# A change to a kernel

A Trainium2 kernel in raw Bass. Each change is traced through the code before it is run; then its result is given, and at the end why.

## The inputs

From the reference program:

~~~python
kernel_name = 'mk_gnn_resnorm_d4_gnn_r64_4beec7'
~~~

The reference program's inputs, by name, type and shape:

~~~text
x: float32 [100000, 64]
src: int32 [50000]
dst: int32 [50000]
edge_attr_32: float32 [50000, 32]
L0_gnn_ws0: float32 [64, 128]
L0_gnn_wn0: float32 [64, 128]
L0_gnn_b0: float32 [128]
L0_gnn_ws1: float32 [128, 128]
L0_gnn_wn1: float32 [128, 128]
L0_gnn_b1: float32 [128]
L0_gnn_ws2: float32 [128, 64]
L0_gnn_wn2: float32 [128, 64]
L0_gnn_b2: float32 [64]
L1_gnn_W1: float32 [64, 64]
L1_gnn_b1: float32 [64]
L1_gnn_W2: float32 [64, 64]
L1_gnn_b2: float32 [64]
L2_gnn_W1: float32 [64, 64]
L2_gnn_b1: float32 [64]
L2_gnn_W2: float32 [64, 64]
L2_gnn_b2: float32 [64]
L3_gnn_mW1: float32 [160, 128]
L3_gnn_mb1: float32 [128]
L3_gnn_mW2: float32 [128, 64]
L3_gnn_mb2: float32 [64]
L3_gnn_uW1: float32 [128, 128]
L3_gnn_ub1: float32 [128]
L3_gnn_uW2: float32 [128, 64]
L3_gnn_ub2: float32 [64]
~~~

## The kernel

This version passes the check below. Parts that the changes do not touch are left out, as marked.

~~~python
import concourse.bass as bass
from concourse import mybir
from contextlib import ExitStack
F32, BF16, I32, U8 = mybir.dt.float32, mybir.dt.bfloat16, mybir.dt.int32, mybir.dt.uint8
ALU = mybir.AluOpType
ACT = mybir.ActivationFunctionType
AX = mybir.AxisListType
P = 128
NT = 16
BN = P * NT
GT = 8
ET = 8
HT = 4
D = 64
H = 128
DE = 32
EPS = 1e-5
RB = 8
RING = RB * ET
IX = 4 * ET
SKEWS = 4
# ... lines 22 to 25 left out
        self.nb = -(-nodes // BN) + 1
# ... lines 27 to 31 left out
        self.rows = self.nb * BN
# ... lines 33 to 35 left out
def build(nc, z, a, out):
    ctx = ExitStack()
    NB = z.nb
    def sb(name, shape, dt=F32):
        return ctx.enter_context(nc.sbuf_tensor(name, shape, dt))
    def dram(name, shape, dt=F32):
        return nc.dram_tensor(name, shape, dt).ap()
# ... lines 43 to 46 left out
    def kept(name):
        return f"{name}_{current[0]}" if name[0:2] == "g_" else name
    def S(name):
        if name in POOL_DMAS:
            key = kept(name)
            if key not in soft:
                soft[key] = ctx.enter_context(nc.semaphore(key))
            return soft[key]
        if name not in names:
            names[name] = sets[current[0]][len(names)]
        return names[name]
    def since(name):
        return base.get(kept(name), 0) if name in POOL_DMAS else first[0]
# ... lines 60 to 69 left out
    def now(uses):
        return uses + (1 + first[0])
    def before(uses):
        return uses + first[0]
    def landed(name, uses, dmas=1):
        return uses * (16 * dmas) + (16 * dmas + since(name))
    s1_t, n1_t = dram("s1_t", [z.rows, H]), dram("n1_t", [z.rows, H])
    s2_t, n2_t = dram("s2_t", [z.rows, D]), dram("n2_t", [z.rows, D])
    x1_t, y1_t, y2_t = (dram(n, [z.rows, D]) for n in ("x1_t", "y1_t", "y2_t"))
    x2_t, x3_t = dram("x2_t", [z.rows, D]), dram("x3_t", [z.rows, D])
    own_t = dram("own_t", [z.rows, D])
# ... lines 81 to 86 stand in the diff
    pref_d = dram("pref_d", [5, 32 * 32], I32)
    def block_of(table, m, width):
        return table[bass.ds(m * BN, BN), :].rearrange("(p j) f -> p (j f)", p=P)
    src_ix = sb("src_ix", [P, z.ix_columns], I32)
    dst_ix = sb("dst_ix", [P, z.ix_columns], I32)
    dst_f = sb("dst_f", [P, z.etiles])
    window = sb("window", [P, 3, z.wide])
    slots = sb("slots", [1, 3, z.tiles], I32)
    flag = sb("flag", [1, 4], I32)
    deg = sb("deg", [P, z.tiles])
    invdeg = sb("invdeg", [P, z.tiles])
    dis = deg
    ident = sb("ident", [P, P])
    iota = sb("iota", [P, P])
    eps_c = sb("eps_c", [P, 1])
# ... lines 102 to 110 left out
    b1r, b2r, bg2r, bi2r, bm2r, bu2r = (
        sb(n, [P, w]) for n, w in (("b1r", H), ("b2r", D), ("bg2r", D), ("bi2r", D), ("bm2r", D), ("bu2r", D)))
    ps_all = ctx.enter_context(nc.psum_tensor("ps_all", [P, 8 * 512], F32))
    ps = [ps_all[:, 512 * i:512 * (i + 1)] for i in range(8)]
    def work(name, bytes_):
        return sb(name, [P, bytes_ // 4])
    HOT = NT * P
    RING_D, RING_H = SKEWS * RING * (D + 1), RING * H
    arena = sb("arena", [P, RING_D + 2 * HOT])
    ring = arena[:, 0:RING_H]
    load_a = [work(f"load_a{u}", NT * H * 4) for u in range(2)]
    load_b = [work(f"load_b{u}", NT * D * 4) for u in range(2)]
    store_a = [work(f"store_a{u}", NT * H * 4) for u in range(2)]
    store_b = [work(f"store_b{u}", NT * H * 4) for u in range(2)]
    tmp = [[work(f"tmp{k}{q}", 2048) for q in range(2)] for k in range(2)]
# ... lines 126 to 132 stand in the diff
    def setup():
        pro = ExitStack()
        def tb(name, shape, dt=F32):
            return pro.enter_context(nc.sbuf_tensor(name, shape, dt))
        E = z.etiles
        ring_i = ring[:, :].bitcast(I32)
        used = [0]
        def part(n, dt=I32):
            v = ring_i[:, used[0]:used[0] + n]
            used[0] += n
            assert used[0] <= RING_H
            return v if dt == I32 else v.bitcast(dt)
# ... lines 145 to 159 left out
        skew = tb("skew", [P, z.wide // P], I32)
# ... lines 161 to 169 left out
        with nc.Block() as block:
            n_loads = [0]
            @block.sync
            def _(sp):
# ... lines 174 to 209 left out
                for table, k in ((win_d, 0), (skew_d, 4)):
                    sp.dma_start(table[NT:z.tiles], pref_d[k, 0:NR]).then_inc(S("tabs2"), 16)
                    sp.dma_start(table[0:NT].rearrange("(o n) -> o n", o=1), zero_i[:, 0:NT]).then_inc(S("tabs2"), 16)
                for k in range(3):
                    sp.dma_start(slot_d[k, NT:z.tiles], pref_d[1 + k, 0:NR]).then_inc(S("tabs2"), 16)
                    sp.dma_start(slot_d[k:k + 1, 0:NT], zero_i[:, 0:NT]).then_inc(S("tabs2"), 16)
# ... lines 216 to 220 left out
                sp.wait_ge(S("tabs2"), 16 * (10 + 2 * len(range(0, left, NT))))
                for k in range(3):
                    sp.dma_start(slots[:, k, :], slot_d[k:k + 1, 0:z.tiles]).then_inc(S("tabs3"), 16)
                with nc.allow_non_contiguous_dma(reason="a table of a few hundred numbers, once"):
                    sp.dma_start(kw[:, :], win_d.rearrange("(c p) -> p c", p=P)).then_inc(S("tabs4"), 16)
                    sp.dma_start(skew[:, :], skew_d.rearrange("(c p) -> p c", p=P)).then_inc(S("tabs4"), 16)
# ... lines 227 to 229 left out
            def _(pool):
# ... lines 231 to 244 left out
                for c in range(NW):
                    if c >= 2:
                        pool.wait_ge(S("winf"), c - 1)
                    for k, ix in enumerate((kw, kw2)):
                        pool.indirect_dma_start(
                            out=win_g[:, c % 2, k, :], out_offset=None, in_=a["dst_rows"],
                            in_offset=bass.IndirectOffsetOnAxis(ap=ix[:, c:c + 1], axis=0)).then_inc(S(f"wing{c % 2}"), 16)
# ... lines 252 to 356 left out
            def _(pe):
# ... lines 358 to 368 left out
                for c in range(NW):
                    pe.wait_ge(S("winf"), c + 1)
                    if c >= 2:
                        pe.wait_ge(S("wins"), c - 1)
                    for k in range(3):
# ... lines 374 to 383 stand in the diff
    class General:
        def __init__(self, sums, width, table=None, direct=None):
            self.sums, self.width, self.table, self.direct = sums, width, table, direct
        def sync(self, sp):
            W = self.width
            sp.wait_ge(S("g_zero"), now(0))
            with sp.Fori(0, z.nb) as m:
                sp.dma_start(block_of(self.sums, m, W), store_a[0][:, 0:NT * W]).then_inc(S("g_cleared"), 16)
            def tile(m, t):
                k = m * ET + t
                sp.wait_ge(S("g_same"), before(k))
                sp.dma_start(g_dst[:, :], a["dst_rows"][bass.ds(k, 1), :].rearrange("o e -> (o e)").partition_broadcast(P)).then_inc(S("g_dst"), 16)
                if self.direct is not None:
                    sp.wait_ge(S("g_sum"), before(k))
                    block = self.direct[bass.ds(m * ET * P, ET * P), :].rearrange("(p t) f -> p t f", t=ET)
                    sp.dma_start(g_rows[:, 0:W], block[:, t, :]).then_inc(S("g_direct"), 16)
# ... lines 400 to 402 left out
        def gpsimd(self, pool):
            W = self.width
            pool.memset(g_mask[:, :], 1.0).then_inc(S("g_mask"), 1)
            pool.wait_ge(S("g_mask"), before(1))
            pool.affine_select(out=g_mask[:, :], in_=g_mask[:, :], compare_op=ALU.is_gt, fill=0.0, base=0,
                               pattern=[[-1, P]], channel_multiplier=1).then_inc(S("g_mask"), 1)
            pool.wait_ge(S("g_cleared"), before(16 * z.nb))
            with pool.Fori(0, z.etiles) as k:
                pool.wait_ge(S("g_ix"), now(k))
                gate(pool)
                if self.table is not None:
                    pool.wait_ge(S("g_sum"), before(k))
                    gate(pool)
                    pool.indirect_dma_start(out=g_rows[:, 0:W], out_offset=None, in_=self.table,
                                            in_offset=bass.IndirectOffsetOnAxis(ap=g_ix[:, 0:1], axis=0)).then_inc(S("g_rows"), 16)
                pool.indirect_dma_start(out=g_old[:, 0:W], out_offset=None, in_=self.sums,
                                        in_offset=bass.IndirectOffsetOnAxis(ap=g_ix[:, 1:2], axis=0)).then_inc(S("g_old"), 16)
                pool.wait_ge(S("g_new"), now(k))
# ... lines 421 to 424 left out
                pool.wait_ge(S("g_put"), landed("g_put", k))
                pool.sem_inc(S("g_stored"), 1)
            pool.sem_inc(S("g_all"), 1)
        def vector(self, ve):
            W = self.width
            V = nc.vector
            V.memset(store_a[0][:, 0:NT * W], 0.0).then_inc(S("g_zero"), 1)
            if self.table is None and self.direct is None:
                V.memset(g_rows[:, 0:W], 1.0).then_inc(S("g_zero"), 1)
            ve.wait_ge(S("g_mask"), before(2))
            with ve.Fori(0, z.etiles) as k:
# ... lines 436 to 441 left out
                ve.wait_ge(S("g_dst"), before(k * 16 + 16))
                ve.wait_ge(S("g_sum"), before(k))
                V.tensor_scalar(g_same[:, :], g_dst[:, :], dst_f[:, bass.ds(k, 1)], None, ALU.is_equal).then_inc(S("g_same"), 1)
                ve.wait_ge(S("g_same"), now(k))
# ... lines 446 to 453 left out
                ve.wait_ge(S("g_old"), landed("g_old", k))
                V.tensor_tensor(g_new[:, 0:W], ps[0][:, 0:W], g_old[:, 0:W], ALU.add).then_inc(S("g_new"), 1)
        def tensor(self, pe):
            W = self.width
            if self.table is None and self.direct is None:
                pe.wait_ge(S("g_zero"), before(2))
            with pe.Fori(0, z.etiles) as k:
                pe.wait_ge(S("g_same"), now(k))
                pe.wait_ge(S("g_new"), before(k))
                if self.table is not None or self.direct is not None:
                    pe.wait_ge(S("g_rows" if self.direct is None else "g_direct"), landed("g_rows" if self.direct is None else "g_direct", k))
                pe.matmul(ps[0][:, 0:W], g_same[:, :], g_rows[:, 0:W], start=True, stop=True).then_inc(S("g_sum"), 1)
# ... lines 466 to 469 left out
            carry("g_rows", 16 * z.etiles)
# ... lines 471 to 486 left out
    def exists(m):
        return not isinstance(m, int) or m < NB
    def exists_before(m):
        return not isinstance(m, int) or m > 0
    def pre_of(q):
        return tmp[1][q][:, :]
    def later(m, i, u):
        return m + 1, i + u, 1 - u
# ... lines 495 to 499 left out
    def gather_pool(pool, table, W, pitch, parts):
        def block(m, v, i, c):
            if v % 4 == 0:
                pool.wait_ge(S("ix"), landed("ix", c))
            if not isinstance(m, int) or m >= 2:
                pool.wait_ge(S(f"rows{v % 2}"), landed(f"rows{v % 2}", i - 1, ET))
            n = ET // len(parts)
            for k, summed in enumerate(parts):
# ... lines 508 to 510 left out
                for t in range(k * n, k * n + n):
                    at = v * ET + t
                    pool.indirect_dma_start(
                        out=slot_rows(at, W, pitch), out_offset=None, in_=table,
                        in_offset=bass.IndirectOffsetOnAxis(ap=ix_now[:, at:at + 1], axis=0)).then_inc(S(f"rows{v % 2}"), 16)
# ... lines 516 to 522 left out
        for m in range((n + 1) * RB, NB):
            block(m, m % RB, m // 2, m // 4)
    def hot_matrices(at, q, pairs=False):
        if pairs:
            return arena[:, at:at + 2 * HOT].rearrange("p (q k j n) -> p q k j n", q=2, k=2, j=GT)[:, q]
        return arena[:, at:at + HOT].rearrange("p (q j n) -> p q j n", q=2, j=GT)[:, q]
    def one_hots(ve, m, q, at, pairs=False):
        V = nc.vector
        if pairs:
            V.tensor_tensor(hot_matrices(at, q, True),
                            iota[:, :].unsqueeze(1).unsqueeze(1).to_broadcast([P, 2, GT, P]),
                            window[:, 0:2, bass.ds(m * NT + q * GT, GT)].unsqueeze(3).to_broadcast([P, 2, GT, P]),
                            ALU.is_equal).then_inc(S(f"hot{q}"), 1)
        else:
            V.tensor_tensor(hot_matrices(at, q),
# ... lines 538 to 547 stand in the diff
            max_val=(RING if pairs else SKEWS * RING) - 1,
            skip_runtime_bounds_check_because="the table holds remainders by RING, and which of the skewed rings")[1]
            for k in ((0, 1) if pairs else (2,))]
    def sums(pe, tiles, out, W, at, places):
        first, n = tiles[0], len(places)
        def both(ap):
            return ap.rearrange("p (o w) -> p o w", o=1).to_broadcast([P, 2, W])
        for j in tiles:
            for k in range(n):
                rows = arena[:, bass.ds(places[k][j - first] * W, W)]
                wide = W == D and j % GT < GT - 1
                hot = hot_matrices(at, j // GT, True)[:, k, j % GT, :] if n == 2 else hot_matrices(at, j // GT)[:, j % GT, :]
                last = pe.matmul(out(j, 2) if wide else out(j, 1), hot,
                                 both(rows) if wide else rows, start=(k == 0), stop=(k == n - 1))
# ... lines 562 to 572 left out
    def norm_center(ve, m, pre, act_groups=()):
# ... lines 574 to 582 left out
        for q in range(2):
            if q not in act_groups:
                ve.wait_ge(S(f"nm{q}"), now(m))
                V.tensor_tensor(tiles3(tmp[0][q][:, :]), tiles3(pre(q)),
                                stat[:, q, 1, :].unsqueeze(2).to_broadcast([P, GT, D]), ALU.add).then_inc(S(f"xc{q}"), 1)
    def norm_square(act, m, q, pre, by_act=False, adds=False):
        A = nc.scalar
        if by_act:
            act.wait_ge(S(f"nm{q}"), now(m))
            for j in range(GT):
                last = A.activation(store_a[1][:, (NT + q * GT + j) * D:(NT + q * GT + j + 1) * D], pre(q)[:, j * D:(j + 1) * D], ACT.Square,
                                    bias=stat[:, q, 1, j:j + 1], accum_out=stat[:, q, 2, j:j + 1])
            last.then_inc(S(f"vs{q}"), 1)
        elif adds:
            act.wait_ge(S(f"xc{q}"), now(m))
            act.wait_ge(S(f"sd{q}"), before(m))
            for j in range(GT):
                last = A.activation(sq[q][:, j * D:(j + 1) * D], tmp[0][q][:, j * D:(j + 1) * D], ACT.Square,
                                    accum_out=stat[:, q, 2, j:j + 1])
            last.then_inc(S(f"vs{q}"), 1)
        else:
            act.wait_ge(S(f"xc{q}"), now(m))
            act.wait_ge(S(f"vs{q}"), before(m))
            A.activation(sq[q][:, :], tmp[0][q][:, :], ACT.Square).then_inc(S(f"sq{q}"), 1)
# ... lines 607 to 616 left out
    def norm_var(ve, m, act_groups=()):
        for q in range(2):
            if q not in act_groups:
                ve.wait_ge(S(f"sq{q}"), now(m))
                nc.vector.tensor_reduce(stat[:, q, 2, :], tiles3(sq[q][:, :]), AX.X, ALU.add).then_inc(S(f"vs{q}"), 1)
    def norm_out(ve, m, to, act_groups=()):
# ... lines 623 to 628 left out
        for q in range(2):
# ... lines 630 to 632 left out
            else:
                V.tensor_tensor(tiles3(group(to, q)), tiles3(tmp[0][q][:, :]),
                                stat[:, q, 4, :].unsqueeze(2).to_broadcast([P, GT, D]), ALU.mult).then_inc(S(f"out{q}"), 1)
    class Pass:
        ahead = 3
        double = True
        W = D
        pitch = D
# ... lines 641 to 644 left out
        def load_block(self, sp, m, u):
            for table, buf, W in self.loads:
                sp.dma_start(buf[u][:, 0:NT * W], block_of(table, m, W)).then_inc(S(f"in{u}"), 16)
        def load_sums(self, sp, m, u):
            sp.dma_start(general_sums(u, self.W), block_of(self.gen.sums, m, self.W)).then_inc(S(f"sums{u}"), 16)
        def load_index(self, sp, c):
            sp.dma_start(ix_now[:, bass.ds((c % 2) * IX, IX)], src_ix[:, bass.ds(c * IX, IX)]).then_inc(S("ix"), 16)
        def sync_rows_first(self, sp):
            self.load_index(sp, 0)
        def sync_rows_second(self, sp):
            sp.wait_ge(S("ix"), landed("ix", 0, self.lists))
            self.load_index(sp, 1)
        rows_signal, rows_dmas, lists = "rows", ET, 1
        def next_index(self, sp, m, i, v):
            if v % 4 == 2 and exists(m + 6):
                c = m // 4 if isinstance(m, int) else self.chunk
                for k in range(2):
                    name = f"{self.rows_signal}{k}"
                    sp.wait_ge(S(name), landed(name, i, self.rows_dmas))
                sp.wait_ge(S("ix"), landed("ix", c + 1, self.lists))
                self.load_index(sp, c + 2)
        def sync_rows(self, sp, m, i, u, v):
            self.next_index(sp, m, i, v)
        def sync_loop(self, sp, windows):
# ... lines 669 to 692 left out
                self.load_kept_last(sp)
            if windows:
                for m in range(2, self.skew_lead):
                    self.skewed(sp, m, m // 2, m % 2)
# ... lines 697 to 704 stand in the diff
                for table, buf, W, signals in self.stores:
                    for name in signals:
                        sp.wait_ge(S(name), now(m))
                    sp.dma_start(block_of(table, m, W), buf[u][:, 0:NT * W]).then_inc(S(f"put{u}"), 16)
                if windows:
                    self.sync_hot(sp, m, i, u)
            n = (NB - 4) // 4
# ... lines 712 to 715 left out
            for m in range(n * 4, NB):
                body(m, m // 2, m % 2, m)
            for u in range(2):
                sp.wait_ge(S(f"put{u}"), before(16 * len(self.stores) * (NB // 2)))
# ... lines 720 to 724 left out
        def sync_hot(self, sp, m, i, u):
            if self.from_kept:
                self.load_kept_next(sp, m, u)
        def inputs_in(self, eng, i, u):
            eng.wait_ge(S(f"in{u}"), landed(f"in{u}", i, len(self.loads)))
        def stored(self, eng, i, u):
            eng.wait_ge(S(f"put{u}"), before(i * 16 * len(self.stores)))
        def sums_here(self, ve, m, i, u, q, windows):
            if windows:
                ve.wait_ge(S(f"agg{q}"), now(m))
                return self.bank(u, q)[:, 0:GT * D]
            ve.wait_ge(S(f"sums{u}"), landed(f"sums{u}", i))
            return group(general_sums(u, D), q)
        two_windows = False
# ... lines 739 to 745 stand in the diff
            if self.two_windows or not exists(m):
                return
            self.rows_landed(sp, m, i, u)
            sp.sem_inc(S("copying"), 1)
            if not isinstance(m, int) or m >= 2:
                sp.wait_ge(S("agg0"), before(m - 1))
            sp.sem_inc(S("copying"), 1)
            W, at = self.pitch, (m % RB) * ET
            last = (at + (RING - 1)) % RING
            def ring_of(k, slot, n):
                return bass.ds((slot + k * RING) * W, n * W)
            for k in range(1, SKEWS):
                low = k * STEP
# ... lines 759 to 765 stand in the diff
            pe.wait_ge(S(f"mean{q}"), before(m))
        def collect(self, pe, m, i, u, q, places):
            if not exists(m):
                return
            if q == 0:
                self.rows_in(pe, i, u)
            pe.wait_ge(S(f"hot{q}"), now(m))
            self.bank_free(pe, m, q)
# ... lines 774 to 780 stand in the diff
        def hot(self, ve, m, u, q, windows):
            if windows and exists(m) and not self.from_kept:
                back = 2 if self.double else 1
                if not isinstance(m, int) or m >= back:
                    ve.wait_ge(S(self.hot_used[q]), before(m + (1 - back)))
                one_hots(ve, m, q, self.hot_at(u), self.two_windows)
# ... lines 787 to 794 stand in the diff
                    for q in range(2):
                        sp.wait_ge(S(f"hot{q}"), now(m - 2))
                self.load_kept(sp, m, m % 2)
        def load_kept_next(self, sp, m, u):
            if exists(m + 4):
                for q in range(2):
                    sp.wait_ge(S(f"hot{q}"), now(m + 2))
                self.load_kept(sp, m + 4, u)
        def widen_group(self, act, m, i, u, q, windows):
            if not windows or not exists(m):
                return
# ... lines 806 to 812 stand in the diff
        def widen_ahead(self, act, m, i, u, windows):
            self.widen(act, m + 3, i + 1 + u, 1 - u, windows)
        def hot_ahead(self, ve, m, u, q, windows):
            self.hot(ve, m + self.ahead, (u + self.ahead) % 2, q, windows)
# ... lines 817 to 830 left out
        def scalar_loop(self, act, windows):
            bodies(act, lambda m, i, u: self.scalar(act, m, i, u, windows), by=TURN if windows else 2,
                   behind=4 if self.from_kept else 2)
# ... lines 834 to 872 left out
    def pair_transposes(pe, src, bank):
        for r in range(GT // 2):
            last = pe.transpose(bank[:, r * P:(r + 1) * P], src[:, r * P:(r + 1) * P], ident[:, :])
        return last
    def pair_products(pe, lhs, w, bank):
        for r in range(GT // 2):
            last = pe.matmul(bank[:, r * P:(r + 1) * P], lhs[:, r * P:(r + 1) * P], w[:, :], start=True, stop=True)
        return last
    class Sage2(Pass):
# ... lines 882 to 887 stand in the diff
            if not isinstance(m, int) or m >= 2:
                pe.wait_ge(S(f"mean{q}"), before(m - 1))
        inputs_ahead = 1
        tensor_behind = 4
# ... lines 892 to 895 left out
        def load_kept_after(self, sp, back, m, u):
            for q in range(2):
                sp.wait_ge(S(f"hot{q}"), now(m - back))
            self.load_kept(sp, m, u)
        def sync_hot_first(self, sp, m, i, u):
            if exists(m + 5):
                self.load_kept_after(sp, 2, m + 5, 1 - u)
        def sync_hot(self, sp, m, i, u):
            pass
# ... lines 905 to 939 left out
        def scalar_loop(self, act, windows):
            for m in range(2):
                self.widen(act, m, 0, m, windows)
            for q in range(2):
                norm_square(act, 0, q, pre_of, adds=True)
            self.widen(act, 2, 1, 0, windows)
            self.widen_group(act, 3, 1, 1, 0, windows)
            super().scalar_loop(act, windows)
        def scalar(self, act, m, i, u, windows):
# ... lines 949 to 951 left out
            for q in range(2):
                act.wait_ge(S(f"tr{q}"), now(m))
                act.wait_ge(S(f"mm{q}"), before(m))
                nc.scalar.activation(tp[q][:, :], ps[2 + q], ACT.Copy).then_inc(S(f"ev{q}"), 1)
# ... lines 956 to 984 left out
            self.turn(pe, m + 1, 1 - u)
            if windows:
                self.collect(pe, m + 4, i + 2, u, 0, places)
    class Gcn1(Pass):
# ... lines 989 to 994 stand in the diff
            if not isinstance(m, int) or m >= 2:
                pe.wait_ge(S(f"mean{q}"), before(m - 1))
        def take_block(self, ve, m, i, u, windows):
            V = nc.vector
            if not exists(m):
# ... lines 1000 to 1043 left out
        def scalar_loop(self, act, windows):
            for m in range(3):
                self.widen(act, m, m // 2, m % 2, windows)
            super().scalar_loop(act, windows)
        def front(self, pe, m, i, u, windows, places=None):
# ... lines 1049 to 1106 left out
        def scalar_loop(self, act, windows):
            self.squares(act, 0, 0)
            super().scalar_loop(act, windows)
# ... lines 1110 to 1122 left out
    class Gin(Pass):
# ... lines 1124 to 1127 left out
        def take(self, ve, m, i, u, q, windows):
# ... lines 1129 to 1133 left out
            nc.vector.tensor_tensor(load_a[q][:, 0:GT * D], agg, group(load_b[u], q), ALU.add).then_inc(S(f"mean{q}"), 1)
        def vector(self, ve, m, i, u, windows):
            V = nc.vector
            for q in range(2):
                self.take(ve, *later(m, i, u), q, windows)
            for q in range(2):
                ve.wait_ge(S(f"mm{q}"), now(m))
                ve.wait_ge(S(f"out{q}"), before(m))
                V.tensor_tensor(tiles3(tmp[0][q][:, :]), tiles3(ps[6 + q]), row(bi2r), ALU.add).then_inc(S(f"sum{q}"), 1)
            for q in range(2):
                ve.wait_ge(S(f"last{q}"), now(m))
# ... lines 1145 to 1151 stand in the diff
            if not exists(m):
                return
            for q in range(2):
                act.wait_ge(S(f"tr{q}"), now(m))
                act.wait_ge(S(f"hid{q}"), before(m))
                nc.scalar.activation(tp[q][:, :], ps[2 + q], ACT.Copy).then_inc(S(f"ev{q}"), 1)
        def bent(self, act, m):
            if not exists(m):
# ... lines 1160 to 1165 left out
        def scalar_loop(self, act, windows):
            for m in range(2):
                self.widen(act, m, 0, m, windows)
            self.turned(act, 0)
            self.bent(act, 0)
            self.widen(act, 2, 1, 0, windows)
            super().scalar_loop(act, windows)
        def scalar(self, act, m, i, u, windows):
            for q in range(2):
                act.wait_ge(S(f"sum{q}"), now(m))
                nc.scalar.activation(tmp[1][q][:, :], tmp[0][q][:, :], ACT.Relu).then_inc(S(f"last{q}"), 1)
            ahead = m + 3, i + 1 + u, 1 - u
# ... lines 1178 to 1184 stand in the diff
        def tensor(self, pe, m, i, u, windows):
            if windows:
                places = self.places(m + 1, 0)
            for q in range(2):
# ... lines 1189 to 1191 left out
            if windows:
                self.collect(pe, *later(m, i, u), 0, places)
# ... lines 1194 to 1213 left out
    class Chunks(Pass):
# ... lines 1215 to 1218 left out
        def collect_chunk(self, pe, m, i, u, c, places):
# ... lines 1220 to 1223 left out
            if c % 2 == 0:
                pe.wait_ge(S(f"hot{c // 2}"), now(m))
            pe.wait_ge(S(f"mean{c}"), before(m))
            W = self.pitch
            sums(pe, range(c * CT, c * CT + CT), lambda j, n: ps[c][:, (j % CT) * W:(j % CT + n) * W],
                 W, self.hot_at(u), places).then_inc(S(f"agg{c}"), 1)
# ... lines 1230 to 1238 left out
    class Sage0(Chunks):
        pitch = D + 1
# ... lines 1241 to 1248 left out
        def load_block(self, sp, m, u):
            sp.dma_start(load_a[u][0:D, :], a["x_cols"][:, bass.ds(m * BN, BN)]).then_inc(S(f"in{u}"), 16)
        def take(self, ve, m, i, u, q, windows):
# ... lines 1252 to 1254 left out
            for c in (2 * q, 2 * q + 1):
# ... lines 1256 to 1262 left out
                else:
                    ve.wait_ge(S(f"sums{u}"), landed(f"sums{u}", i))
# ... lines 1265 to 1272 left out
        def vector_loop(self, ve, windows):
            for q in range(2):
                nc.vector.memset(load_b[q][:, :], 0.0).then_inc(S("zeros"), 1)
            if windows:
                nc.vector.memset(tiles3(arena[:, 0:RING_D], D + 1)[:, :, D:D + 1], 1.0).then_inc(S("zeros"), 1)
            ve.wait_ge(S("zeros"), before(3 if windows else 2))
            super().vector_loop(ve, windows)
        def vector(self, ve, m, i, u, windows):
            V = nc.vector
            def own(c):
                ve.wait_ge(S(f"nmm{c}"), now(m))
                V.tensor_tensor(tiles3(store_a[u][:, c * 512:(c + 1) * 512], H), tiles3(ps[7], H), row(b1r, H, CT), ALU.add).then_inc(S(f"s1{c}"), 1)
            self.stored(ve, i, u)
            for q in range(2):
# ... lines 1287 to 1289 left out
                self.take(ve, *later(m, i, u), q, windows)
        def scalar_loop(self, act, windows):
            nc.scalar.activation(stat[:, 1, 4, 0:1], eps_c[:, :], ACT.Relu)
            super().scalar_loop(act, windows)
        def hot(self, ve, m, u, q, windows):
# ... lines 1295 to 1308 stand in the diff
                for u in range(2):
                    sp.wait_ge(S(f"stow{u}"), before(16 * (NB // 2)))
        def scalar(self, act, m, i, u, windows):
            A = nc.scalar
            self.stored(act, i, u)
            def evacuate(c):
                act.wait_ge(S(f"tr{c}"), now(m))
                A.activation(load_a[u][D:P, c * 512:(c + 1) * 512], ps[4][D:P, :], ACT.Copy).then_inc(S(f"ev{c}"), 1)
# ... lines 1317 to 1320 left out
            def neighbours(c):
                act.wait_ge(S(f"nmm{c}"), now(m))
                A.activation(store_b[u][:, c * 512:(c + 1) * 512], ps[6], ACT.Copy).then_inc(S(f"n1{c}"), 1)
# ... lines 1324 to 1333 left out
        def products(self, pe, m, c):
# ... lines 1335 to 1340 left out
            tile_products(pe, tp[c % 2], w1[:, H:2 * H], ps[7]).then_inc(S(f"nmm{c}"), 1)
# ... lines 1342 to 1344 left out
        def front(self, pe, m, i, u, windows):
# ... lines 1346 to 1358 left out
            def next_sums(c):
                if windows:
                    self.collect_chunk(pe, *later(m, i, u), c, places[c])
                    if c < 3:
# ... lines 1363 to 1390 stand in the diff
        def take(self, ve, m, i, u, q, windows):
            if not exists(m):
                return
            self.inputs_in(ve, i, u)
            for c in (2 * q, 2 * q + 1):
# ... lines 1396 to 1398 left out
                else:
                    ve.wait_ge(S(f"sums{u}"), landed(f"sums{u}", i))
                    agg = general_sums(u, H)[:, c * 512:(c + 1) * 512]
# ... lines 1402 to 1408 left out
        def vector(self, ve, m, i, u, windows):
            self.stored(ve, i, u)
            for q in range(2):
                self.take(ve, *later(m, i, u), q, windows)
                self.hot_ahead(ve, m, u, q, windows)
                for c in (2 * q, 2 * q + 1):
                    ve.wait_ge(S(f"mm{c}"), now(m))
                    nc.vector.tensor_tensor(tiles3(store_a[u][:, c * 256:(c + 1) * 256]), tiles3(ps[6 + c % 2], H)[:, :, 0:D],
                                            row(b2r, D, CT), ALU.add).then_inc(S(f"s2{c}"), 1)
        def scalar(self, act, m, i, u, windows):
# ... lines 1419 to 1424 left out
            def neighbours(c):
                act.wait_ge(S(f"s2{c}"), now(m))
                A.activation(tiles3(store_b[u][:, c * 256:(c + 1) * 256]), tiles3(ps[6 + c % 2], H)[:, :, D:H], ACT.Copy).then_inc(S(f"n2{c}"), 1)
            hidden(0)
# ... lines 1429 to 1438 stand in the diff
            for q in range(2):
                if windows:
                    places = self.places(m + 1, 2 * q)
                for c in (2 * q, 2 * q + 1):
# ... lines 1443 to 1445 left out
                if windows:
                    self.collect(pe, *later(m, i, u), q, places)
# ... lines 1448 to 1451 left out
    class Messages(Pass):
        def emit(self):
            other = next_pass(self.number)
            gathered = store_a
            with nc.Block() as block:
                @block.sync
                def _(sp):
                    start_at_one(sp, other)
                    def general():
                        def index(c):
                            for buf, ix in ((ix_now, src_ix), (ix_dst, dst_ix)):
                                sp.dma_start(buf[:, bass.ds((c % 2) * IX, IX)], ix[:, bass.ds(c * IX, IX)]).then_inc(S("ix"), 16)
                        def edges(m, u):
                            sp.dma_start(load_a[u][0:DE, 0:ET * P], a["edge_cols"][:, bass.ds(m * ET * P, ET * P)]).then_inc(S(f"in{u}"), 16)
# ... lines 1466 to 1469 left out
                        def body(m, i, u, v, c):
                            if v % 4 == 0 and exists(m + 4):
                                sp.wait_ge(S("tr1"), before(m))
                                sp.wait_ge(S("ix"), landed("ix", c, 2))
# ... lines 1474 to 1478 left out
                            sp.dma_start(msg_t[bass.ds(m * ET * P, ET * P), :].rearrange("(p t) f -> p (t f)", p=P),
                                         store_b[u][:, 0:ET * D]).then_inc(S(f"put{u}"), 16)
# ... lines 1481 to 1486 left out
                        for u in range(2):
                            sp.wait_ge(S(f"put{u}"), before(16 * (NB // 2)))
                    both_ways(sp, general, lambda: None)
                @block.gpsimd
                def _(pool):
                    def general():
                        def body(m, v, c):
                            if v % 4 == 0:
                                pool.wait_ge(S("ix"), landed("ix", c, 2))
                            for h in range(2):
                                pool.wait_ge(S(f"tr{h}"), before(m))
                                gate(pool)
                                for t in range(HT):
                                    for k, ix in enumerate((ix_now, ix_dst)):
                                        to, at = t * P + k * D, v * ET + h * HT + t
                                        pool.indirect_dma_start(
                                            out=gathered[h][:, to:to + D], out_offset=None, in_=x3_t,
                                            in_offset=bass.IndirectOffsetOnAxis(ap=ix[:, at:at + 1], axis=0)).then_inc(S(f"pair{h}"), 16)
# ... lines 1505 to 1525 left out
                def _(act):
                    def general():
                        def body(m, i, u):
                            for h in range(2):
                                act.wait_ge(S(f"tr{h}"), now(m))
                                nc.scalar.activation(tp[h][:, :], ps[h], ACT.Copy).then_inc(S(f"ev{h}"), 1)
# ... lines 1532 to 1537 left out
                def _(pe):
                    def general():
                        def body(m, i, u):
                            for h in range(2):
                                pe.wait_ge(S(f"pair{h}"), landed(f"pair{h}", m, 2 * HT))
                                pe.wait_ge(S(f"ev{h}"), before(m))
                                tile_transposes(pe, gathered[h], ps[h]).then_inc(S(f"tr{h}"), 1)
                            pe.wait_ge(S(f"in{u}"), landed(f"in{u}", i))
# ... lines 1546 to 1556 left out
    class Update(Pass):
# ... lines 1558 to 1562 left out
        def pairs(self, u, h):
# ... lines 1564 to 1580 left out
        def load_index(self, sp, c):
            for buf, ix in ((ix_now, src_ix), (ix_dst, dst_ix)):
                sp.dma_start(buf[:, bass.ds((c % 2) * IX, IX)], ix[:, bass.ds(c * IX, IX)]).then_inc(S("ix"), 16)
        def load_edges(self, sp, n, u):
            sp.dma_start(self.edges(u)[0:DE, :], a["edge_cols"][:, bass.ds(n * ET * P, ET * P)]).then_inc(S(f"edges{u}"), 16)
# ... lines 1586 to 1592 left out
        def sync_rows(self, sp, m, i, u, v):
            if exists(m + 3):
                sp.wait_ge(S("mhid1"), now(m + 1))
                self.load_edges(sp, m + 3, 1 - u)
            self.next_index(sp, m, i, v)
        def gpsimd_windows(self, pool):
            def block(m, v, i, c):
                u = v % 2
                if v % 4 == 0:
                    pool.wait_ge(S("ix"), landed("ix", c, 2))
                if not isinstance(m, int) or m >= 2:
                    pool.wait_ge(S(f"pair{u}"), landed(f"pair{u}", i - 1, 2 * ET))
# ... lines 1605 to 1607 left out
                for h in range(2):
                    for t in range(HT):
                        for k, ix in enumerate((ix_now, ix_dst)):
                            to, at = t * P + k * D, v * ET + h * HT + t
                            pool.indirect_dma_start(
                                out=self.pairs(u, h)[:, to:to + D], out_offset=None, in_=x3_t,
                                in_offset=bass.IndirectOffsetOnAxis(ap=ix[:, at:at + 1], axis=0)).then_inc(S(f"pair{u}"), 16)
# ... lines 1615 to 1671 left out
        def own(self, act, m, i, u):
# ... lines 1673 to 1675 left out
            for q in range(2):
                for s in range(2):
                    act.wait_ge(S(f"utr{s}"), before(m * 2))
                nc.scalar.activation(tiles3(load_a[q][:, 0:self.MINE], P)[:, :, 0:D], tiles3(group(load_b[u], q)), ACT.Copy).then_inc(S(f"own{q}"), 1)
        def turned(self, act, kind, c, m, windows):
            n, s = self.use(kind, c, m), c % 2
            act.wait_ge(S(f"{kind}tr{s}"), now(n))
            self.wait_former(act, "hid", kind, c, m, windows)
            nc.scalar.activation(tp[s][:, :], ps[2 + s], ACT.Copy).then_inc(S(f"{kind}ev{s}"), 1)
# ... lines 1685 to 1689 left out
        def message_units(self, act, m, windows):
            if windows and exists(m + 2):
                for h in range(2):
                    self.turned(act, "m", h, m, windows)
                for h in range(2):
                    self.bent(act, "m", h, m, windows)
        def scalar_loop(self, act, windows):
            for m in (-2, -1):
# ... lines 1698 to 1706 stand in the diff
                self.bent(act, "u", c, m, windows)
            self.own(act, *later(m, i, u))
# ... lines 1709 to 1714 stand in the diff
            if kind == "m":
                pe.wait_ge(S(f"pair{u}"), landed(f"pair{u}", i + 1, 2 * ET))
                source = self.pairs(u, c)
            else:
# ... lines 1719 to 1723 left out
        def hidden(self, pe, kind, c, m, i, u, windows):
# ... lines 1725 to 1727 left out
            if kind == "m":
                pe.wait_ge(S(f"edges{u}"), landed(f"edges{u}", i + 1))
# ... lines 1730 to 1741 left out
        def collect(self, pe, m, i, u, q, places):
# ... lines 1743 to 1746 left out
            pe.wait_ge(S(f"hot{q}"), now(m))
            pe.wait_ge(S(f"mean{q}"), before(m))
            sums(pe, range(q * GT, q * GT + GT), lambda j, n: ps[q][:, (j % GT) * D:(j % GT + n) * D],
                 D, self.hot_at(u), places).then_inc(S(f"agg{q}"), 1)
# ... lines 1751 to 1815 left out
    class Degrees(Pass):
        loads = ()
        stores = ()
        def emit(self):
            other = next_pass(self.number)
            with nc.Block() as block:
                @block.sync
                def _(sp):
                    start_at_one(sp, other)
                    def general():
# ... lines 1826 to 1830 left out
                        sp.wait_ge(S("deg"), now(NB - 1))
# ... lines 1832 to 1836 left out
                def _(ve):
                    def general():
                        self.gen.vector(ve)
                        with ve.Fori(0, NB) as m:
                            ve.wait_ge(S("sums0"), landed("sums0", m))
                            nc.vector.tensor_scalar(deg[:, bass.ds(m * NT, NT)], tiles3(general_sums(0, D))[:, :, 0], 0.0, None, ALU.add).then_inc(S("deg"), 1)
# ... lines 1843 to 1852 left out
        Sage1(4, n1_t, General(sums2_t, H, table=n1_t)).emit()
# ... lines 1854 to 1895 left out
~~~

## The check

Each version is built for the chip and then run in the instruction-level simulator with its race detector on. The run must end, and the outputs must be finite and agree with the reference within bounds. A version can fail by a data race, a semaphore race, a deadlock, NaN or inf, wrong values, a read of memory that it has not written, or a refusal by the build. The simulator fills memory that was never written with NaN and refuses most reads of bytes that still belong to an earlier tile.

## Change 1, to the kernel above

~~~diff
--- before.py
+++ after.py
@@ -81,6 +81,7 @@
     msg_t = dram("msg_t", [z.etiles * P, D])
     sums_t, sums2_t = dram("sums_t", [z.rows, D]), dram("sums2_t", [z.rows, H])
     hot_d = dram("hot_d", [z.nb * P, NT * P], U8)
+    pairs_d = dram("pairs_d", [z.nb * P, 2 * NT * P], U8)
     win_d = dram("win_d", [z.wide], I32)
     slot_d = dram("slot_d", [3, z.wide], I32)
     skew_d = dram("skew_d", [z.wide], I32)
@@ -126,7 +127,7 @@
     tp = [work(f"tp{q}", 2048) for q in range(2)]
     tq = [work(f"tq{q}", 2048) for q in range(2)]
     stat = sb("stat", [P, 2, 6, GT])
-    bytes8 = [sb(f"bytes8_{u}", [P, HOT], U8) for u in range(2)]
+    bytes8 = [sb(f"bytes8_{u}", [P, 2 * HOT], U8) for u in range(2)]
     sq = [work(f"sq{q}", 2048) for q in range(2)]
     ix_now = sb("ix_now", [P, 2 * IX], I32)
     ix_dst = sb("ix_dst", [P, 2 * IX], I32)
@@ -374,10 +375,9 @@
                         last = pe.transpose(ps[4 + c % 2][:, k * P:(k + 1) * P], win_f[:, c % 2, k, :], ident[:, :])
                     last.then_inc(S("wint"), 1)
         pro.close()
-    g_rows, g_old = work("g_rows", H * 4), work("g_old", H * 4)
-    g_new, g_same, g_low = work("g_new", H * 4), work("g_same", P * 4), work("g_low", P * 4)
-    g_mask = sb("g_mask", [P, P])
-    g_dst = sb("g_dst", [P, P], I32)
+    g_rows, g_old, g_new, g_same, g_low, g_mask, g_dst = (
+        arena[:, RING_D + k * P:RING_D + (k + 1) * P] for k in range(7))
+    g_dst = g_dst.bitcast(I32)
     g_small = sb("g_small", [P, 4])
     g_ix = sb("g_ix", [P, 3], I32)
     BIG = 1 << 22
@@ -538,10 +538,14 @@
                             iota[:, :].unsqueeze(1).to_broadcast([P, GT, P]),
                             window[:, 2, bass.ds(m * NT + q * GT, GT)].unsqueeze(2).to_broadcast([P, GT, P]),
                             ALU.is_equal).then_inc(S(f"hot{q}"), 1)
-    def kept_matrices(u, q):
-        return bytes8[u][:, :].rearrange("p (q j n) -> p q j n", q=2, j=GT)[:, q]
-    def kept_block(m):
-        return hot_d[bass.ds(m * P, P), :]
+    def kept_matrices(u, q, pairs=False):
+        if pairs:
+            return bytes8[u][:, :].rearrange("p (q k j n) -> p q k j n", q=2, k=2, j=GT)[:, q]
+        return bytes8[u][:, 0:HOT].rearrange("p (q j n) -> p q j n", q=2, j=GT)[:, q]
+    def kept_block(m, pairs=False):
+        return (pairs_d if pairs else hot_d)[bass.ds(m * P, P), :]
+    def kept_bytes(u, pairs=False):
+        return bytes8[u][:, 0:2 * HOT if pairs else HOT]
     def places_of(m, tiles, pairs=False):
         return [nc.values_load_multi_w_load_instructions(
             slots[0:1, k, bass.ds(m * NT + tiles[0], len(tiles))], engines=(mybir.EngineType.PE,), min_val=0,
@@ -697,8 +701,8 @@
             def body(m, i, u, v):
                 if windows:
                     to = (u + self.skew_lead) % 2
+                    self.sync_rows(sp, m, i, u, v)
                     self.skewed(sp, m + self.skew_lead, i + (u + self.skew_lead - to) // 2, to)
-                    self.sync_rows(sp, m, i, u, v)
                 next_inputs(m + self.inputs_ahead, (u + self.inputs_ahead) % 2)
                 if windows:
                     self.sync_hot_first(sp, m, i, u)
@@ -739,7 +743,10 @@
         skew_lead = 2
         SKEW_DMAS = 3 * (SKEWS - 1)
         def rows_in(self, pe, i, u):
-            pe.wait_ge(S(f"skew{u}"), landed(f"skew{u}", i, self.SKEW_DMAS))
+            if self.two_windows:
+                pe.wait_ge(S(f"rows{u}"), landed(f"rows{u}", i, ET))
+            else:
+                pe.wait_ge(S(f"skew{u}"), landed(f"skew{u}", i, self.SKEW_DMAS))
         def rows_landed(self, sp, m, i, u):
             sp.wait_ge(S(f"rows{u}"), landed(f"rows{u}", i, ET))
         def skewed(self, sp, m, i, u):
@@ -759,7 +766,7 @@
                 for a, b, to, source, n in ((low, P, at, at, ET), (0, low, at, at + 1, ET - 1), (0, low, last, at, 1)):
                     sp.dma_start(arena[a:b, ring_of(k, to, n)], arena[a:b, ring_of(0, source, n)]).then_inc(S(f"skew{u}"), 16)
         def places(self, m, q):
-            return places_of(m, range(q * GT, q * GT + GT)) if exists(m) else None
+            return places_of(m, range(q * GT, q * GT + GT), self.two_windows) if exists(m) else None
         def bank(self, u, q):
             return ps[q]
         def bank_free(self, pe, m, q):
@@ -774,7 +781,9 @@
             sums(pe, range(q * GT, q * GT + GT), lambda j, n: self.bank(u, q)[:, (j % GT) * D:(j % GT + n) * D],
                  D, self.hot_at(u), places).then_inc(S(f"agg{q}"), 1)
         def hot_at(self, u):
-            return RING_D + u * HOT if self.double else RING_H
+            if self.two_windows:
+                return RING * self.pitch + u * 2 * HOT
+            return RING_D + u * HOT
         hot_used = ("agg0", "agg1")
         from_kept = False
         tensor_behind = 2
@@ -787,8 +796,17 @@
         def hots(self, ve, m, u, windows):
             for q in range(2):
                 self.hot(ve, m, u, q, windows)
+        def narrow(self, act, m, i, u, q):
+            act.wait_ge(S(f"hot{q}"), now(m))
+            act.wait_ge(S(f"stow{u}"), before(i * 16))
+            nc.scalar.activation(kept_matrices(u, q, self.two_windows), hot_matrices(self.hot_at(u), q, self.two_windows),
+                                 ACT.Copy).then_inc(S(f"narrow{q}"), 1)
+        def stow(self, sp, m, u):
+            for q in range(2):
+                sp.wait_ge(S(f"narrow{q}"), now(m))
+            sp.dma_start(kept_block(m, self.two_windows), kept_bytes(u, self.two_windows)).then_inc(S(f"stow{u}"), 16)
         def load_kept(self, sp, m, u):
-            sp.dma_start(bytes8[u][:, :], kept_block(m)).then_inc(S(f"kept{u}"), 16)
+            sp.dma_start(kept_bytes(u, self.two_windows), kept_block(m, self.two_windows)).then_inc(S(f"kept{u}"), 16)
         def load_kept_first(self, sp):
             for m in range(4):
                 if m >= 2:
@@ -806,7 +824,8 @@
             act.wait_ge(S(f"kept{u}"), landed(f"kept{u}", i))
             if not isinstance(m, int) or m >= 2:
                 act.wait_ge(S(self.hot_used[q]), before(m - 1))
-            nc.scalar.activation(hot_matrices(self.hot_at(u), q), kept_matrices(u, q), ACT.Copy).then_inc(S(f"hot{q}"), 1)
+            nc.scalar.activation(hot_matrices(self.hot_at(u), q, self.two_windows), kept_matrices(u, q, self.two_windows),
+                                 ACT.Copy).then_inc(S(f"hot{q}"), 1)
         def widen(self, act, m, i, u, windows):
             for q in range(2):
                 self.widen_group(act, m, i, u, q, windows)
@@ -882,6 +901,7 @@
         loads = ((s2_t, load_a, D), (a["x_rows"], load_b, D))
         stores = ((x1_t, store_a, D, ("out0", "out1")), (y1_t, store_b, D, ("y0", "y1")))
         consumed = ("pre0", "pre1")
+        two_windows = True
         def bank(self, u, q):
             return ps[q + 6 * u]
         def bank_free(self, pe, m, q):
@@ -989,6 +1009,7 @@
         loads = ((y1_t, load_b, D), (x1_t, load_a, D))
         stores = ((y2_t, store_b, D, ("y0", "y1")), (own_t, store_a, D, ("own0", "own1")))
         consumed = ("mean0", "mean1", "base0", "base1")
+        two_windows = True
         def bank(self, u, q):
             return ps[q + 6 * u]
         def bank_free(self, pe, m, q):
@@ -1145,7 +1166,6 @@
                 V.scalar_tensor_tensor(tmp[1][q][:, :], group(load_b[u], q), 2.0, tmp[1][q][:, :], ALU.mult, ALU.add).then_inc(S(f"pre{q}"), 1)
             norm_center(ve, m, pre_of)
             self.hots_ahead(ve, m, u, windows)
-            norm_var(ve, m)
             self.stored(ve, i, u)
             norm_out(ve, m, store_a[u])
         def turned(self, act, m):
@@ -1178,7 +1198,7 @@
             self.turned(act, m + 1)
             self.widen_group(act, *ahead, 0, windows)
             for q in range(2):
-                norm_square(act, m, q, pre_of)
+                norm_square(act, m, q, pre_of, adds=True)
             self.bent(act, m + 1)
             norm_root(act, m)
             self.widen_group(act, *ahead, 1, windows)
@@ -1295,14 +1315,8 @@
             if windows and (not isinstance(m, int) or 2 <= m < NB):
                 ve.wait_ge(S(f"narrow{q}"), before(m - 1))
             super().hot(ve, m, u, q, windows)
-        def narrow(self, act, m, i, u, q):
-            act.wait_ge(S(f"hot{q}"), now(m))
-            act.wait_ge(S(f"stow{u}"), before(i * 16))
-            nc.scalar.activation(kept_matrices(u, q), hot_matrices(self.hot_at(u), q), ACT.Copy).then_inc(S(f"narrow{q}"), 1)
         def sync_hot(self, sp, m, i, u):
-            for q in range(2):
-                sp.wait_ge(S(f"narrow{q}"), now(m))
-            sp.dma_start(kept_block(m), bytes8[u][:, :]).then_inc(S(f"stow{u}"), 16)
+            self.stow(sp, m, u)
         def sync_loop(self, sp, windows):
             super().sync_loop(sp, windows)
             if windows:
@@ -1363,28 +1377,41 @@
                         places[c + 1] = self.places(m + 1, c + 1)
             turn(0)
             self.inputs_in(pe, i, u)
+            next_sums(0)
             turn(1)
             hidden(0)
-            next_sums(0)
+            next_sums(1)
             turn(2)
             hidden(1)
             self.products(pe, m, 0)
-            next_sums(1)
+            next_sums(2)
             turn(3)
             hidden(2)
             self.products(pe, m, 1)
-            next_sums(2)
+            next_sums(3)
             hidden(3)
             self.products(pe, m, 2)
-            next_sums(3)
     class Sage1(Chunks):
         W = H
         pitch = H
         ahead = 2
-        double = False
         two_windows = True
-        def rows_in(self, pe, i, u):
-            pe.wait_ge(S(f"rows{u}"), landed(f"rows{u}", i, ET))
+        def hot(self, ve, m, u, q, windows):
+            if windows and (not isinstance(m, int) or 2 <= m < NB):
+                ve.wait_ge(S(f"narrow{q}"), before(m - 1))
+            super().hot(ve, m, u, q, windows)
+        def sync_hot(self, sp, m, i, u):
+            self.stow(sp, m, u)
+        def sync_loop(self, sp, windows):
+            super().sync_loop(sp, windows)
+            if windows:
+                for u in range(2):
+                    sp.wait_ge(S(f"stow{u}"), before(16 * (NB // 2)))
+        def scalar_loop(self, act, windows):
+            if windows:
+                for q in range(2):
+                    self.narrow(act, 0, 0, 0, q)
+            super().scalar_loop(act, windows)
         loads = ((s1_t, load_a, H),)
         stores = ((s2_t, store_a, D, ("s23",)), (n2_t, store_b, D, ("n23",)))
         consumed = ("mean3",)
@@ -1429,10 +1456,14 @@
             hidden(1)
             neighbours(0)
             neighbours(1)
+            if windows and exists(m + 1):
+                self.narrow(act, *later(m, i, u), 0)
             hidden(2)
             hidden(3)
             neighbours(2)
             neighbours(3)
+            if windows and exists(m + 1):
+                self.narrow(act, *later(m, i, u), 1)
         def tensor(self, pe, m, i, u, windows):
             def former(name, c):
                 pe.wait_ge(S(f"{name}{(c + 2) % 4}"), now(m) if c >= 2 else before(m))
@@ -1698,9 +1729,9 @@
                 self.message_units(act, m, windows)
             self.own(act, 0, 0, 0)
             self.message_units(act, 0, windows)
+            self.turned(act, "u", 0, 0, windows)
             bodies(act, lambda m, i, u: self.scalar(act, m, i, u, windows), by=TURN if windows else 2, behind=4)
         def scalar(self, act, m, i, u, windows):
-            self.turned(act, "u", 0, m, windows)
             for c in range(4):
                 if c < 3:
                     self.turned(act, "u", c + 1, m, windows)
@@ -1709,6 +1740,8 @@
             self.message_units(act, m + 1, windows)
             for q in range(2):
                 norm_square(act, m, q, pre_of)
+            if exists(m + 1):
+                self.turned(act, "u", 0, m + 1, windows)
             norm_root(act, m)
         def turn(self, pe, kind, c, m, i, u, windows):
             n, s = self.use(kind, c, m), c % 2
~~~

### Trace

1. Hunks in order.
- `pairs_d` is a new DRAM table, `[z.nb*P, 2*NT*P]` U8. `bytes8` doubles to `2*HOT` bytes per buffer.
- Seven `g_*` buffers move into `arena` at `RING_D + k*P`.
- `kept_matrices`, `kept_block` and `kept_bytes` gain a pairs form.
- In the sync body `sync_rows` moves ahead of `skewed`.
- `rows_in`, `places` and `hot_at` depend on `two_windows`. `narrow`, `stow`, `load_kept` and `widen_group` are shared.
- Sage2 and Gcn1 set `two_windows`.
- Gin drops `norm_var` and squares with `adds=True`.
- Sage0 loses its own `narrow`, and the PE order of `next_sums` changes.
- Sage1 becomes double buffered and stores its matrices (`narrow*`, `stow*`).
- Update moves `turned("u", 0, ...)` to the end of the previous trip.

2. Arena extents. RING = 64 and RING_D = 4*64*65 = 16640. HOT = 2048, so the arena holds 20736 words. Sage1 starts its matrices at 64*128 = 8192, with u=1 at 12288, ending at 16384. Sage2 and Gcn1 start at 4096 and 8192, ending at 12288. Each begins exactly where its ring of 64 rows ends. The other passes keep 16640 + u*2048. All are in bounds and disjoint.

3. `g_*` in the arena: 7*128 = 896 words from 16640, inside the 4096 tail. Does a ring or matrix use them at once? General.gpsimd, vector and tensor run in the general branch, where `hot` does nothing (`if windows`). Setup views stay under RING_H = 8192. `g_mask` is written by memset and `affine_select` before `ve.wait_ge(S("g_mask"), before(2))`, and `g_dst` by its DMA. The placement of `general_sums` is left out, but it is loaded after the accumulation has finished with the `g_*` bytes, unless a left-out line says otherwise. Slices of a slice keep 128 partitions, and the int32 bitcast preserves the width.

4. Space. `bytes8` adds 2*2048 = 4096 bytes per partition. The removed buffers free 3*512 + 4*512 = 3584. Net growth is 512 bytes; the whole total cannot be formed from the printed lines.

5. Sage1 writing its matrices. `hot(m)` waits `agg` to `before(m-1)`. Block 2 reuses u=0 and needs one completion, block 0. It also waits `narrow{q}` at `before(1)`, so the ScalarE read of block 0 is finished. Block 3 needs two of each. The last block NB-1 needs NB-2 of each, which covers NB-3, its former user. WAR is closed on both readers.

6. Sage1 byte buffers. `narrow(0)` runs in the prologue. Scalar trip 0 narrows block 1 with i=0, u=1 and waits for 0 stores. Trip 1 narrows block 2 with i=1, u=0 and waits 16 on `stow0`, the store of block 0. Sync issues that after `s23`/`n23` of block 0 and `narrow{q}` of block 0. In a middle trip m, `narrow(m+1)` needs the store of m-1, whose inputs were completed by trip m-1. The last trip is stopped by `exists(m+1)`. Every one of the NB blocks is stored, and the end waits `16*(NB//2)` per parity.

7. Could those waits close a cycle? DVE at trip m builds `hot(m+2)` and needs `narrow(m)`, issued in scalar trip m-1. Scalar trip m needs `hot(m+1)`, built in vector trip m-1. The prologue narrow needs `hot(0)`, built with no former user. Every edge points backwards, so no cycle appears.

8. Kept bytes. Sage1 stores `(q k j n)` into `pairs_d`, all 4096 bytes. Sage2 and Gcn1 load `kept_bytes(u, True)` and widen with the same view. Sage0 stores 2048 bytes into `hot_d`, which is read with the `0:HOT` view. Names and layouts match. ScalarE reads U8 and writes float32 in SBUF, as before.

9. Two-window sums with W = D. For j=0, k=0 a wide matmul starts across columns 0..127, k=1 adds across the same columns, then j=1 starts anew on 64..191. j=7 is narrow, ending at 512. The Trainium skill's PSUM page says a start clears the bank's bits, not its data; tile j is finished before j+1 starts, so finished sums survive. `places_of` returns two lists with maximum 63, matching the unskewed ring.

10. Rows for Sage2 and Gcn1. `skewed` returns at once for `two_windows`, and PE waits `rows{u}` at `16*ET*(i+1)`. Pool waits for the previous use of a parity before adding more, so partial counts from two blocks cannot mix. Does anything still wait for `skew` or `copying`? `gather_pool` has no class-specific branch printed and already serves Sage1, which skips those increments. Its guard for reusing slots is left out. PE places now take 16 values per half; the register limit is not shown.

11. Sync swap. Body m now waits rows of m, m+1 before copying m+2. Blocks m and m+1 were copied earlier, so collecting them does not need the later copy. For Update, `mhid1` of m+1 belongs to the message units two ahead and needs aggregates that depend on skew up to about m. That is already issued.

12. Gin. `adds=True` waits `xc{q}` at `now(m)` and `sd{q}` at `before(m)`, writes `stat[:, q, 2, j]` and increments `vs{q}` once, the count `norm_var` supplied. `tmp[0][q]` is not rewritten until `out{q}`. The old `sq` consumer is gone with its wait. Closed on printed lines, with `norm_root` left out.

13. Sage0 PE order. `next_sums(c)` now follows `turn(c)` for all four c. It waits `mean{c}` of block m, the value that chunk's turn consumes, and `hot` of m+1, built two ahead. It writes only `ps[c]`, after the mean was taken. No later product is needed.

14. Update. Unit u0 of block 0 is taken in the prologue; trip m takes u0 of m+1 after `own(m+1)` and `message_units(m+1)`; the last trip stops. The order of units is unchanged, but it now precedes `norm_root(m)`. Would `utr0` of m+1 need that root? Only if DVE takes the mean of m+1 after `norm_out(m)`; Update's vector order is left out. The other passes that print their order take the later block first.

15. Forecast. The riskiest new access is DVE overwriting a Sage1 matrix buffer that ScalarE narrows, closed by `ve.wait_ge(S(f"narrow{q}"), before(m - 1))`. The remaining doubt lies in Update's moved wait, registers and the slot guard, all in left-out lines. No printed line yields a fault, so a pass is expected.

Verdict before the run: it passes the check (chance of passing: 77 in 100).

### Result

The version passed the check.

## Why change 1 passed

A near version deadlocked:

~~~text
DeadlockException: Deadlock detected!
simulate(): machine quiescent with 7 timeline(s) still parked — deadlock:
  The program has branches, so an instruction said to be still to come may never run.
  Core 0: SP is stuck at I-39880 (FusedRegOps, just before kernel.py:712): set0_10 (Sem110) is 1 and must be >= 2. DVE I-9133 (TensorTensor, kernel.py:1438) would add 1, but comes 27 instructions after I-9048, where DVE is stuck; 35 more instructions would add to it.
[cut]
~~~

From that version to this one:

~~~diff
--- before.py
+++ after.py
@@ -1408,4 +1408,9 @@
                 for u in range(2):
                     sp.wait_ge(S(f"stow{u}"), before(16 * (NB // 2)))
+        def scalar_loop(self, act, windows):
+            if windows:
+                for q in range(2):
+                    self.narrow(act, 0, 0, 0, q)
+            super().scalar_loop(act, windows)
         loads = ((s1_t, load_a, H),)
         stores = ((s2_t, store_a, D, ("s23",)), (n2_t, store_b, D, ("n23",)))
@@ -1452,12 +1457,12 @@
             neighbours(0)
             neighbours(1)
-            if windows:
-                self.narrow(act, m, i, u, 0)
+            if windows and exists(m + 1):
+                self.narrow(act, *later(m, i, u), 0)
             hidden(2)
             hidden(3)
             neighbours(2)
             neighbours(3)
-            if windows:
-                self.narrow(act, m, i, u, 1)
+            if windows and exists(m + 1):
+                self.narrow(act, *later(m, i, u), 1)
         def tensor(self, pe, m, i, u, windows):
             def former(name, c):
~~~

The riskiest place is Sage1's new wait in `hot`. Vector trip m calls `hot_ahead(ve, m, u, q, windows)` with `ahead = 2`, so it waits on `narrow{q}` at `before(m + 1)`, which means block m is already narrowed. Only after that does the same trip issue, for that half, the `tensor_tensor` adds of `b2r` that signal `s2{c}`.

The near version issued `self.narrow(act, m, i, u, 0)` after `neighbours(0)` and `neighbours(1)`, which wait for `s20` and `s21` of block m. On trip 0, DVE held `hot(2)` for `narrow0` of block 0. ScalarE held that narrow behind `s20` of block 0, which DVE had not reached. Both queues are in program order, so this is a cycle.

The message fits: SP needs `set0_10` at 2 and finds 1, and the DVE `TensorTensor` that would add to it comes 27 instructions after the stuck I-9048. That `set0_10` is `s23`, and that I-9048 is the gated `hot`, is likely; the message names neither.

This version narrows block 0 before the loop with `self.narrow(act, 0, 0, 0, q)`, and block m+1 in trip m with `self.narrow(act, *later(m, i, u), 0)`. The narrow that DVE trip m needs then comes from scalar trip m-1, or for trip 0 from before the loop. The rule follows from the code's waits and issue order.

The trace in hindsight. The forecast was right. Step 7 decided it: it asks whether the waits close a cycle and places `narrow(m)` in scalar trip m-1, with the prologue narrow for block 0, which is exactly what the near version lacked. Step 15 names the same wait, though as an overwrite guard.

Step 11 is false in "Body m now waits rows of m, m+1 before copying m+2": `next_index` waits only if `v % 4 == 2 and exists(m + 6)`, so in at most one body of four.

Steps 3, 10, 12 and 14 rested partly on left-out lines, as did the end of step 11, "depend on skew up to about m", a guess. The pass settles the build's space, the PE registers, the slot guard and Update's moved wait for this build and run; it settles nothing about a chip.

To carry over. When one engine's look-ahead build gains a wait on another engine's copy, check on trip 0 that the copy is issued before anything waiting for results the first engine produces later in that same trip.
